# A change to a kernel

A Trainium2 kernel in raw Bass. Each change is traced through the code before it is run; then its result is given, and at the end why.

## The inputs

From the reference program:

~~~python
kernel_name = 'mk_flamingo_gated_d2_seqx_r4_f7f04f'
~~~

The reference program's inputs, by name, type and shape:

~~~text
x: float32 [1, 2048, 256]
ctx_1024: float32 [1, 1601, 256]
mask_BxS2_bf1: bool [1, 1601]
g_xattn: float32 [2]
g_ffn: float32 [2]
L0_xattn_gm: float32 [256]
L0_xattn_bm: float32 [256]
L0_xattn_gl: float32 [256]
L0_xattn_bl: float32 [256]
L0_xattn_Wq: float32 [256, 1024]
L0_xattn_Wk: float32 [256, 1024]
L0_xattn_Wv: float32 [256, 1024]
L0_xattn_Wo: float32 [1024, 256]
L0_ffn_W1: float32 [1024, 256]
L0_ffn_b1: float32 [1024]
L0_ffn_W2: float32 [256, 1024]
L0_ffn_b2: float32 [256]
L0_ffn_scale: float32 []
L1_xattn_Wq: float32 [256, 256]
L1_xattn_bq: float32 [256]
L1_xattn_Wk: float32 [256, 256]
L1_xattn_bk: float32 [256]
L1_xattn_Wv: float32 [256, 256]
L1_xattn_bv: float32 [256]
L1_xattn_Wo: float32 [256, 256]
L1_xattn_bo: float32 [256]
L1_ffn_wqkv: float32 [2, 256, 1536]
L1_ffn_q_scale: float32 [2, 64]
L1_ffn_k_scale: float32 [2, 64]
L1_ffn_wo: float32 [2, 512, 256]
L1_ffn_ln_g: float32 [2, 256]
L1_ffn_ln_b: float32 [2, 256]
L1_ffn_w1: float32 [2, 256, 1364]
L1_ffn_b1: float32 [2, 1364]
L1_ffn_w2: float32 [2, 682, 256]
L1_ffn_b2: float32 [2, 256]
~~~

## The kernel

This version passes the check below. Parts that the changes do not touch are left out, as marked.

~~~python
import numpy as np
import concourse.bass as bass
from concourse import mybir
from contextlib import ExitStack
fp32 = mybir.dt.float32
fp16 = mybir.dt.float16
bf16 = mybir.dt.bfloat16
fp32r = mybir.dt.float32r
int32 = mybir.dt.int32
ALU = mybir.AluOpType
ACT = mybir.ActivationFunctionType
AX = mybir.AxisListType
P = 128
S, D = 2048, 256
CTX = 1601
ST = S // P
CT = -(-CTX // P)
CLAST = CTX - (CT - 1) * P
DK = D // P
EPS = 1e-5
BANK = 512
# ... lines 22 to 29 left out
LEAD = 2
# ... lines 31 to 47 left out
class Memory:
# ... lines 49 to 52 left out
        self.gate = self.sbuf("gate", [P, 4])
        self.mean = self.sbuf("mean", [P, ST])
        self.rstd = self.sbuf("rstd", [P, ST])
        self.PS = ctx.enter_context(nc.psum_tensor("PS", [P, 8, BANK], fp32))
    def sbuf(self, name, shape, dtype=fp32):
        return self.ctx.enter_context(self.nc.sbuf_tensor(name, shape, dtype))
    def sem(self, name):
        self.sems[name] = self.free.pop() if self.free else self.ctx.enter_context(self.nc.semaphore(name))
# ... lines 61 to 85 left out
        sb = lambda n, s, d=fp32: own.enter_context(nc.sbuf_tensor(f"{name}_{n}", s, d))
# ... lines 87 to 137 left out
def layernorm_transposed(nc, m, name, src, dst, dst0, groups, affine=None, twice=False, sems=None, loads=None):
    token_statistics(nc, m, name, src, groups * 4, twice, sems, loads)
    sems = sems or name
    with ExitStack() as own:
        staged = [own.enter_context(nc.sbuf_tensor(f"{name}_staged{i}", [P, 4, D], fp32)) for i in range(2)]
        normed, transposed, moved = m.sem(f"{sems}_normed"), m.sem(f"{sems}_tr"), m.sem(f"{sems}_mv")
        with nc.Block() as block:
            @block.vector
            def _(dve):
                for g in range(groups):
# ... lines 148 to 153 left out
                    last.then_inc(normed, 1)
            @block.scalar
            def _(act):
                for g in range(groups):
                    act.wait_ge(transposed, g + 1)
                    for k in range(DK):
                        out = dst[:, k, g * BANK + dst0:(g + 1) * BANK + dst0]
                        bank = m.PS[:, 2 * g + k, :]
# ... lines 162 to 168 left out
            def _(pe):
                for g in range(groups):
                    pe.wait_ge(normed, g + 1)
# ... lines 172 to 178 left out
        for s, (c0, n) in enumerate(spans):
# ... lines 180 to 193 left out
def context_attention(nc, m, ctx_d, mask_d, valid_d, affines_d, wq_d, wk_d, wv_d, wo_d):
    with ExitStack() as own:
        sb = lambda n, s, d=fp32: own.enter_context(nc.sbuf_tensor(f"a_{n}", s, d))
# ... lines 197 to 200 left out
        with nc.sbuf_tensor("a_ctx", [P, 16, D], fp32) as ctx_tok:
            with ExitStack() as masks:
# ... lines 203 to 205 left out
                with nc.Block() as block:
# ... lines 207 to 221 left out
                    def _(dve):
# ... lines 223 to 232 left out
                        for h in range(2):
                            row = slice(64 * h + 32, 64 * h + 33)
                            nc.vector.tensor_scalar(aux_k[row, 0:LAT0], mask_f[row, :], -MASKED, MASKED,
                                                    ALU.mult, ALU.add)
            layernorm_transposed(nc, m, "a_ctx", ctx_tok, kvT, 0, 4, (aff[:, 0, :], aff[:, 1, :]))
        layernorm_transposed(nc, m, "a_lat", m.X, kvT, LAT0, 4, (aff[:, 2, :], aff[:, 3, :]), twice=True)
        K_hi, K_lo = ([sb(f"K_{part}{e}", [P, KEYS], fp16) for e in range(2)] for part in ("hi", "lo"))
        Q_hi, Q_lo = ([sb(f"Q_{part}{e}", [P, S], fp16) for e in range(2)] for part in ("hi", "lo"))
        V = [sb(f"V{e}", [P, KT, P]) for e in range(2)]
        probs = [sb(f"probs{i}", [P, 2 * BANK]) for i in range(4)]
        prob_sums = [sb(f"prob_sums{i}", [P, 2 * BANK]) for i in range(2)]
        ones = sb("ones", [P, AD])
        wqkv = [sb(f"w{n}", [P, DK, P]) for n in "qkv"]
        wo = sb("wo", [P, D])
        heads_outT = sb("heads_outT", [P, S])
        inverse, half = sb("inverse", [P, BANK]), sb("half", [P, BANK])
        squares = [sb(f"squares{i}", [P, BANK], bf16) for i in range(4)]
        head_ones = sb("head_ones", [P, 32], bf16)
        peaks, top, bound = sb("peaks", [P, 3]), sb("top", [1, 3]), sb("bound", [1, 1])
        passed = sb("passed", [1, 2])
        spans = [(0, 4 * BANK), (4 * BANK, KEYS - 4 * BANK)]
        partial, negated = sb("partial", [P, len(spans), 2, ST]), sb("negated", [P, ST])
        ones_cleared = m.sem("a_ones_cleared")
# ... lines 256 to 263 left out
        NKU, NQU, NVU = -(-KEYS // BANK), S // BANK, -(-KT // 4)
        UNITS, NORMS = NKU + NQU + NVU, NKU + NQU
        CHUNKS = S // BANK
        STEPS = CHUNKS * KT
        MIXES = ST // 2
# ... lines 269 to 281 stand in the diff
        projected, split_hi, unit_free = (m.sem(f"a_{n}") for n in ("projected", "hi", "unit_free"))
        scored, exped, applied, summed = (m.sem(f"a_{n}") for n in ("scored", "exped", "applied", "summed"))
        totalled, inverted, block_out = (m.sem(f"a_{n}") for n in ("totalled", "inverted", "block_out"))
        held = m.sem("a_held")
        halved, heads_done = m.sem("a_halved"), m.sem("a_heads_done")
        mixed, added = (m.sem(f"a_{n}") for n in ("mixed", "added"))
        squared, normed, peaked, peaks_turned, topped, bounded = (
            m.sem(f"a_{n}") for n in ("squared", "normed", "peaked", "peaks_turned", "topped", "bounded"))
# ... lines 290 to 298 left out
        with nc.Block() as block:
            @block.sync
            def _(sp):
                def load_w(i):
                    sp.wait_ge(projected, i * UNITS)
                    for w, w_d in zip(wqkv, (wq_d, wk_d, wv_d)):
                        sp.dma_start(w[:], w_d[ds(i, 1)].rearrange("o p k n -> p (o k) n")).then_inc(w_loaded, 16)
                def load_wo(i):
                    sp.wait_ge(mixed, i * MIXES)
# ... lines 308 to 314 left out
            def _(pe):
                def project(i, u, bank):
                    if u == 0:
                        pe.wait_ge(w_loaded, (i + 1) * 48)
                    if u < NORMS:
                        c0, n = kcols[u] if u < NKU else (LAT0 + (u - NKU) * BANK, BANK)
                        w = wqkv[1] if u < NKU else wqkv[0]
                        for k in range(DK):
                            last = nc.tensor.matmul(m.PS[:, bank, 0:n], w[:, k, :], kvT[:, k, c0:c0 + n],
                                                    start=(k == 0), stop=(k == DK - 1))
                    else:
                        t0 = (u - NORMS) * 4
                        for t in range(t0, min(t0 + 4, KT)):
                            for k in range(DK):
                                last = nc.tensor.matmul(m.PS[:, bank, (t - t0) * P:(t - t0 + 1) * P],
                                                        kvT[:, k, t * P:(t + 1) * P], wqkv[2][:, k, :],
                                                        start=(k == 0), stop=(k == DK - 1))
                    last.then_inc(projected, 1)
                def norm(i, g):
                    pe.wait_ge(squared, i * NORMS + 4 * (g + 1))
                    for j in range(4):
                        u = 4 * g + j
                        n = kcols[u][1] if u < NKU else BANK
                        for r in range(BANK // n):
                            last = nc.tensor.matmul(m.PS[32 * j:32 * j + 32, TOTAL, r * n:(r + 1) * n], head_ones[:],
                                                    squares[j][:, 0:n], start=True, stop=True,
                                                    tile_position=(0, 32 * j))
                    last.then_inc(normed, 1)
                def turn_peaks(i):
                    pe.wait_ge(peaked, (i + 1) * 3)
                    for c in range(3):
                        last = nc.tensor.matmul(m.PS[0:1, TOTAL, c * P:(c + 1) * P], peaks[:, c:c + 1], m.ident[:],
# ... lines 347 to 378 left out
                def total(i, c):
                    pe.wait_ge(summed, i * STEPS + (c + 1) * KT)
                    pe.wait_ge(inverted, (i * CHUNKS + c) * PARTS)
                    for h in range(2):
                        last = nc.tensor.matmul(m.PS[64 * h:64 * h + 64, TOTAL, :], ones[:],
                                                prob_sums[c % 2][:, h * BANK:(h + 1) * BANK], start=True, stop=True)
                    last.then_inc(totalled, 1)
# ... lines 386 to 391 stand in the diff
                                                heads_outT[:, t * P:(t + 1) * P], wo[:], start=True, stop=True)
                    last.then_inc(mixed, 1)
                def maxima(i, e):
                    pe.wait_ge(max_cleared, i + 1)
                    for h in range(2):
                        rows = slice(64 * h, 64 * h + 64)
                        base = (i * 2 + h) * MAX_REDUCED
                        for t in range(ST):
                            queries = slice(t * P, (t + 1) * P)
                            for s, (c0, n) in enumerate(spans):
# ... lines 402 to 415 left out
                def steps(i, e, first, last_pair, guarded):
                    score(i, 0, e, guarded)
                    score(i, 1, e, guarded)
                    if not first:
                        total(i - 1, CHUNKS - 1)
                    for n in range(STEPS):
                        if n + 2 < STEPS:
# ... lines 423 to 441 stand in the diff
                        if n == TURN_AT and not last_pair:
# ... lines 443 to 452 stand in the diff
                    pe.wait_ge(unit_free, (i + 1) * UNITS)
                    with pe.If(bits > SAFE_BITS):
                        maxima(i, e)
                        steps(i, e, first, last_pair, True)
                    with pe.Else():
                        nc.tensor.matmul(m.PS[0:1, 0, 0:1], peaks[:, 0:1], m.ident[:, 0:1], start=True,
                                         stop=True).then_inc(max_scored, 2 * MAX_SCORED)
                        steps(i, e, first, last_pair, False)
                for u in range(UNITS):
                    if u >= 4:
                        pe.wait_ge(unit_free, u - 3)
                    if u == UNITS - 1:
                        pe.wait_ge(bounded, 1)
                    project(0, u, u % 4)
                    if u % 4 == 1 and 4 < u < 16:
                        if u > 5:
                            pe.wait_ge(peaked, u // 4 - 1)
                        norm(0, u // 4 - 1)
                    if u == UNITS - 3:
                        turn_peaks(0)
                pairs(pe, pair)
                total(PAIRS - 1, CHUNKS - 1)
                for u in range(MIXES):
                    if u >= 4:
                        pe.wait_ge(added, (PAIRS - 1) * MIXES + (u - 3))
                    mix(PAIRS - 1, u, u % 4)
            @block.scalar
            def _(act):
                nc.scalar.preload_act_table(ACT.Exp)
                def take_unit(i, u, e, bank):
                    act.wait_ge(projected, i * UNITS + (u + 1))
                    if u < NKU:
                        c0, n = kcols[u]
                        nc.scalar.activation(K_hi[e][:, c0:c0 + n], m.PS[:, bank, 0:n], ACT.Copy).then_inc(split_hi, 1)
                    else:
                        c0 = (u - NKU) * BANK
                        nc.scalar.activation(Q_hi[e][:, c0:c0 + BANK], m.PS[:, bank, :], ACT.Copy,
                                             scale=SCALE).then_inc(split_hi, 1)
                def square(i, u, e):
                    act.wait_ge(split_hi, i * NORMS + (u + 1))
                    act.wait_ge(normed, i * 3 + u // 4)
                    c0, n = kcols[u] if u < NKU else ((u - NKU) * BANK, BANK)
                    hi = K_hi[e] if u < NKU else Q_hi[e]
                    nc.scalar.activation(squares[u % 4][:, 0:n], hi[:, c0:c0 + n], ACT.Square).then_inc(squared, 1)
                def take_half(i, c):
                    act.wait_ge(applied, i * STEPS + (c + 1) * KT)
                    act.wait_ge(block_out, i * CHUNKS + c)
                    nc.scalar.activation(half[:], m.PS[:, PVB, :], ACT.Copy).then_inc(halved, 1)
                def pair(i, e, first, last_pair):
                    for n in range(STEPS):
                        act.wait_ge(scored, i * STEPS + (n + 1))
                        if n >= 4 or not first:
                            act.wait_ge(applied, i * STEPS + (n - 3))
                            act.wait_ge(summed, i * STEPS + (n - 3))
                        b0 = 2 * (n % 2)
                        nc.scalar.activation(probs[n % 4][:], m.PS[:, b0:b0 + 2, :].rearrange("p b c -> p (b c)"),
# ... lines 509 to 518 stand in the diff
                    square(0, u, 0)
                pairs(act, pair)
            @block.vector
            def _(dve):
                def take_unit(i, u, e, bank):
                    if u < NORMS:
                        dve.wait_ge(split_hi, i * NORMS + (u + 1))
                    else:
                        dve.wait_ge(projected, i * UNITS + (u + 1))
                    if u < NKU:
                        c0, n = kcols[u]
                        last = nc.vector.tensor_tensor(K_lo[e][:, c0:c0 + n], m.PS[:, bank, 0:n],
                                                       K_hi[e][:, c0:c0 + n], ALU.subtract)
                    elif u < NORMS:
                        c0 = (u - NKU) * BANK
                        last = nc.vector.scalar_tensor_tensor(
                            out=Q_lo[e][:, c0:c0 + BANK], in0=m.PS[:, bank, :], scalar=SCALE,
                            in1=Q_hi[e][:, c0:c0 + BANK], op0=ALU.mult, op1=ALU.subtract)
                    else:
                        t0 = (u - NORMS) * 4
                        n = min(4, KT - t0)
                        last = nc.vector.tensor_tensor(
                            V[e][:, t0:t0 + n, :], m.PS[:, bank, 0:n * P].rearrange("p (t c) -> p t c", c=P),
                            valid[:, t0:t0 + n].unsqueeze(2).to_broadcast([P, n, P]), ALU.mult)
                    last.then_inc(unit_free, 1)
                def peak(i, g):
                    dve.wait_ge(normed, i * 3 + (g + 1))
                    nc.vector.tensor_reduce(peaks[:, g:g + 1], m.PS[:, TOTAL, :], AX.X, ALU.max).then_inc(peaked, 1)
                def bound_of(i):
# ... lines 548 to 551 left out
                    nc.vector.scalar_tensor_tensor(out=bound[:], in0=top[:, 0:1], scalar=top[:, 1:2],
                                                   in1=top[:, 2:3], op0=ALU.max, op1=ALU.mult).then_inc(bounded, 1)
                def take_heads(i, c):
                    dve.wait_ge(halved, i * CHUNKS + (c + 1))
                    nc.vector.tensor_tensor(heads_outT[:, c * BANK:(c + 1) * BANK], m.PS[:, PVB + 1, :], half[:],
                                            ALU.add).then_inc(block_out, 1)
                def invert(i, c, j):
                    if j < PARTS:
                        dve.wait_ge(totalled, i * CHUNKS + (c + 1))
                        part = slice(j * P, (j + 1) * P)
                        nc.vector.reciprocal(inverse[:, part], m.PS[:, TOTAL, part]).then_inc(inverted, 1)
                        return
                    dve.wait_ge(inverted, (i * CHUNKS + (c + 1)) * PARTS)
                    dve.wait_ge(block_out, i * CHUNKS + (c + 1))
                    heads = heads_outT[:, c * BANK:(c + 1) * BANK]
                    nc.vector.tensor_tensor(heads, heads, inverse[:], ALU.mult).then_inc(heads_done, 1)
                def add(i, u, bank):
                    dve.wait_ge(mixed, i * MIXES + (u + 1))
                    x = m.X[:, 2 * u:2 * u + 2, :].rearrange("p t d -> p (t d)")
                    nc.vector.scalar_tensor_tensor(out=x, in0=m.PS[:, bank, :], scalar=m.gate[:, 0:1], in1=x,
                                                   op0=ALU.mult, op1=ALU.add).then_inc(added, 1)
                def accumulate(i, n):
# ... lines 574 to 580 left out
                    if s < CT:
                        nc.vector.scalar_tensor_tensor(out=sums, in0=new, scalar=valid[:, s:s + 1], in1=sums,
                                                       op0=ALU.mult, op1=ALU.add).then_inc(summed, 1)
                    else:
                        nc.vector.tensor_tensor(sums, sums, new, ALU.add).then_inc(summed, 1)
                def pair(i, e, first, last_pair):
# ... lines 587 to 598 left out
                    for n in range(STEPS):
# ... lines 600 to 602 left out
                        if n in INVERT_AT:
                            c, j = INVERT_AT[n]
                            if c < CHUNKS - 1:
                                if c == 2 and j == 0 and not last_pair:
                                    dve.wait_ge(bounded, i + 2)
                                invert(i, c, j)
# ... lines 609 to 617 stand in the diff
                            bound_of(i + 1)
                    take_heads(i, CHUNKS - 1)
                for u in range(UNITS):
                    if u == UNITS - 1:
                        dve.wait_ge(bounded, 1)
                    take_unit(0, u, 0, u % 4)
                    if u % 4 == 1 and 4 < u < 16:
                        peak(0, u // 4 - 1)
                    if u == UNITS - 3:
# ... lines 627 to 634 left out
def lora_ffn(nc, m, w1_d, b1_d, w2_d, b2_d, scale_d):
    with ExitStack() as own:
        sb = lambda n, s, d=fp32: own.enter_context(nc.sbuf_tensor(f"b_{n}", s, d))
# ... lines 638 to 648 left out
        first, rows = sb("first", [P, D]), sb("rows", [1, 16, D])
        outer, updated = m.sem("b_outer"), m.sem("b_updated")
        with nc.Block() as block:
            @block.sync
            def _(sp):
                sp.wait_ge(first_done, 1)
                sp.dma_start(rows[:], first[1:17, :]).then_inc(rows_in, 16)
            @block.vector
            def _(dve):
# ... lines 658 to 660 left out
                for u in range(8):
# ... lines 662 to 664 left out
                    nc.vector.scalar_tensor_tensor(out=w, in0=m.PS[:, u, :], scalar=scale[:], in1=w,
                                                   op0=ALU.mult, op1=ALU.add).then_inc(updated, 1)
# ... lines 667 to 687 left out
        hidden_hi, hidden_lo = ([sb(f"hidden_{part}{i}", [P, HT, BANK]) for i in range(2)] for part in ("hi", "lo"))
# ... lines 689 to 691 left out
        CH = S // BANK
        up, acted, down, biased, added = (m.sem(f"b_{n}") for n in ("up", "acted", "down", "biased", "added"))
# ... lines 694 to 778 left out
def add_projected(nc, m, name, src, w, bias, gate):
    with ExitStack() as own:
        sb = lambda n, s, d=fp32: own.enter_context(nc.sbuf_tensor(f"{name}_{n}", s, d))
        srcT = sb("srcT", [P, DK, S])
        biased_sum = [sb(f"sum{i}", [P, BANK]) for i in range(2)]
        turned, moved, mixed, biased, added = (m.sem(f"{name}_{n}") for n in
# ... lines 785 to 821 left out
def narrow_attention(nc, m, ctxT_d, wq_d, wk_d, wv_d, wo_d, bqk_d, bv_d, bo_d, q_parts, k_parts):
    SCALE = CH_D ** -0.5
    with ExitStack() as own:
        sb = lambda n, s, d=fp32: own.enter_context(nc.sbuf_tensor(f"c_{n}", s, d))
# ... lines 826 to 828 left out
        with ExitStack() as inner:
# ... lines 830 to 832 left out
            with ExitStack() as proj:
                sp_ = lambda n, s, d=fp32: proj.enter_context(nc.sbuf_tensor(f"c_{n}", s, d))
# ... lines 835 to 838 left out
                hi = [sp_("qh", [P, 2, S], fp16), sp_("kh", [P, 2, CTX], fp16)]
# ... lines 840 to 852 left out
                units = [(qk, j, c0, min(BANK, n - c0)) for qk, n in ((1, CTX), (0, S)) for j in range(2)
# ... lines 854 to 857 left out
                squares = [sp_("q_squares", [P, 2, S], bf16), sp_("k_squares", [P, 2, CTX], bf16)]
                head_ones = sp_("head_ones", [P, 2, 32], bf16)
                peaks, top = sp_("peaks", [P, 2]), sp_("top", [1, 2])
                squared, normed, peaked, peaks_turned, topped = (
                    m.sem(f"c_{n}") for n in ("squared", "lengths", "peaked", "peaks_turned", "topped"))
                ones_set = m.sem("c_ones_set")
                with nc.Block() as block:
# ... lines 865 to 873 left out
                    def _(pe):
# ... lines 875 to 883 left out
                        for v in range(NV):
# ... lines 885 to 888 left out
                            if v == 2:
                                pe.wait_ge(ones_set, 1)
                                pe.wait_ge(squared, NU)
                                for qk, n in ((1, CTX), (0, S)):
                                    for c in range(4):
                                        c0 = min(c * BANK, n - BANK)
# ... lines 895 to 973 left out
            turned, inverted, normed, values_in = (m.sem(f"c_{n}") for n in ("turned", "inverted", "normed", "values_in"))
            krows = lambda t: P if t % CT < CT - 1 else CLAST
            with nc.Block() as block:
# ... lines 977 to 1000 left out
                def _(pe):
# ... lines 1002 to 1017 left out
                    def pair(i, first=False):
                        def score(n):
                            t, hp = n // 2, n % 2
                            e, r, c0 = t // CT, krows(t), t % CT * P
# ... lines 1022 to 1124 left out
LH, LD = 8, 64
INNER = LH * LD
HID = 682
GT = -(-HID // P)
DEPTH = 2
V_RING, K_RING, Z_RING = 6, 4, 3
SCORE_BANK, QK_BANK, V_BANK, OUT_BANK = 3, 0, 2, 7
# ... lines 1132 to 1137 left out
def windowed_attention(nc, m, name, Z, t, w, l, s):
    base = l * ST
    with ExitStack() as own:
        sb = lambda n, sh, d=fp32: own.enter_context(nc.sbuf_tensor(f"{name}_{n}", sh, d))
# ... lines 1142 to 1145 left out
        squares = sb("squares", [P, 16, LD])
# ... lines 1147 to 1156 left out
        def after(engine, sem, count):
            if count > 0:
                engine.wait_ge(s[sem], count)
        with nc.Block() as block:
# ... lines 1161 to 1169 left out
            def _(pe):
                def score(w):
# ... lines 1172 to 1174 left out
                    for c in range(4):
                        for e in range(2):
                            rows = slice(64 * e, 64 * e + 64)
                            bank, at = SCORE_BANK + c // 2 * 2 + e, c % 2 * 2 * P
# ... lines 1179 to 1225 left out
                def mix(w):
                    after(pe, "out_moved", base + w + 1)
                    for c in range(4):
                        last = nc.tensor.matmul(m.PS[:, SCORE_BANK + 3, 0:D], heads_outT[:, c, :], wo[:, c, :],
                                                start=(c == 0), stop=(c == 3))
                    last.then_inc(s["mixed"], 1)
                def turn_probs(w, g):
# ... lines 1233 to 1237 left out
                    for p in range(4):
                        for kt in range(2):
                            at = (p % 2 * 2 + kt) * P
# ... lines 1241 to 1243 left out
                def apply(w, g):
# ... lines 1245 to 1249 left out
                    for p in range(4):
                        h = HEAD_AT[4 * g + p]
                        at = h % 4 * (LD + 1)
# ... lines 1253 to 1281 left out
            def _(act):
# ... lines 1283 to 1297 left out
                def move_input(w):
                    after(act, "in_turned", base + w + 1)
                    x, bank = zw[w % Z_RING], m.PS[:, OUT_BANK, 0:DK * P]
# ... lines 1301 to 1306 left out
                def square(w):
                    after(act, "qk_projected", base + w + 1)
                    after(act, "summed", base + w)
                    nc.scalar.activation(squares[:].rearrange("p h d -> p (h d)"),
                                         m.PS[:, QK_BANK:QK_BANK + 2, :].rearrange("p b c -> p (b c)"),
                                         ACT.Square).then_inc(s["squared"], 1)
# ... lines 1313 to 1321 left out
                def root(w):
                    after(act, "summed", base + w + 1)
                    nc.scalar.activation(norms[:, 1, :], norms[:, 0, :], ACT.Sqrt).then_inc(s["rooted"], 1)
# ... lines 1325 to 1347 left out
            def _(dve):
# ... lines 1349 to 1355 left out
                def make_unit(w):
# ... lines 1357 to 1361 left out
                    dve.wait_ge(s["inverted"], base + w + 1)
# ... lines 1363 to 1367 left out
                def normalize(w):
# ... lines 1369 to 1377 left out
                    last.then_inc(s["normed"], 1)
                def mask(w, g):
# ... lines 1380 to 1382 left out
                    nc.vector.tensor_tensor(
                        scores[:, 4 * g:4 * g + 4, :],
                        m.PS[:, SCORE_BANK + 2 * g:SCORE_BANK + 2 * g + 2, :].rearrange("p b (e n) -> p (b e) n", e=2),
                        masks[:, kind:kind + 1, :].to_broadcast([P, 4, 2 * P]), ALU.add).then_inc(s["masked"], 1)
# ... lines 1387 to 1399 left out
                def add(w):
                    after(dve, "mixed", base + w + 1)
                    nc.vector.tensor_tensor(Z[:, w, :], Z[:, w, :], m.PS[:, SCORE_BANK + 3, 0:D],
                                            ALU.add).then_inc(s["added"], 1)
                def sum_squares(w):
                    after(dve, "squared", base + w + 1)
                    after(dve, "clipped", base + w)
                    nc.vector.tensor_reduce(norms[:, 0, :], squares[:], AX.X, ALU.add).then_inc(s["summed"], 1)
                def rotate(w):
# ... lines 1409 to 1411 left out
                    nc.vector.tensor_tensor(rotated[w % 2][:], straight[:].rearrange("p q h d -> p (q h d)"),
                                            crossed[:].rearrange("p q h a d -> p (q h a d)"),
                                            ALU.add).then_inc(s["rotated"], 1)
# ... lines 1415 to 1454 left out
                for w in range(ST):
                    cross(w)
LN_PARTS = ("shifted", "shift_moved", "first_half", "counted", "step", "root_wanted", "root_done", "staged", "h_turned",
            "h_moved", "h_hi", "h_split")
# ... lines 1459 to 1465 stand in the diff
        sb = lambda n, sh, d=fp32: own.enter_context(nc.sbuf_tensor(f"{name}_{n}", sh, d))
        w1, w2 = sb("w1", [P, DK, 2, GT, P]), sb("w2", [P, GT, D])
        b1, b2, aff = sb("b1", [P, 2, GT]), sb("b2", [P, 2, D]), sb("aff", [P, 2, DK])
        w1_hi, w2_hi = sb("w1_hi", [P, DK, 2, GT, P]), sb("w2_hi", [P, GT, D])
        w1_lo, w2_lo = sb("w1_lo", [P, DK, 2, GT, P]), sb("w2_lo", [P, GT, D])
        shifted = [sb(f"shifted{i}", [P, 4, D]) for i in range(2)]
# ... lines 1472 to 1474 left out
        hT_hi, hT_lo = ([sb(f"hT_{part}{i}", [P, DK, BANK]) for i in range(2)] for part in ("hi", "lo"))
        hidden = [sb(f"hidden{i}", [P, BANK]) for i in range(2)]
        hidden_hi, hidden_lo = ([sb(f"hidden_{part}{i}", [P, GT, BANK]) for i in range(2)] for part in ("hi", "lo"))
        gelus = [sb(f"gelu{i}", [P, BANK]) for i in range(2)]
        out_b = [sb(f"out{i}", [P, BANK]) for i in range(2)]
        def after(engine, sem, count):
            if count > 0:
                engine.wait_ge(s[sem], count)
        with nc.Block() as block:
# ... lines 1484 to 1489 left out
            @block.gpsimd
            def _(pool):
                def copy_first_half(c):
# ... lines 1493 to 1502 stand in the diff
                    copy_first_half(c)
# ... lines 1504 to 1514 stand in the diff
                    for k in range(DK):
                        for j in range(4):
                            last = nc.tensor.transpose(m.PS[:, H_BANK + k, j * P:(j + 1) * P],
                                                       shifted[c % 2][:, j, k * P:(k + 1) * P], m.ident[:])
                    last.then_inc(s["h_turned"], 1)
                def raise_tiles(c, tiles):
                    pe.wait_ge(s["h_split"], base + c + 1)
                    for t in tiles:
                        pe.wait_ge(s["w1_split"], l * GT + t + 1)
                        after(pe, "gated", (base + c) * GT + t - 1)
# ... lines 1525 to 1530 left out
                def lower(c):
                    pe.wait_ge(s["w2_split"], l + 1)
                    for u in range(2):
                        pe.wait_ge(s["hidden_split"], (base + c + 1) * GT)
                        after(pe, "biased", (base + c) * 2)
                        for t in range(2):
                            tokens = slice((2 * u + t) * P, (2 * u + t + 1) * P)
                            for h in range(GT):
                                last = split_matmul(nc, m.PS[:, DOWN_BANK + u, t * D:(t + 1) * D],
                                                    (hidden_hi[c % 2][:, h, tokens], hidden_lo[c % 2][:, h, tokens]),
# ... lines 1541 to 1564 stand in the diff
                    nc.scalar.activation(work[:, 7, :], work[:, 6, :], ACT.Sqrt).then_inc(s["root_done"], 1)
                def move_h(c):
                    act.wait_ge(s["h_turned"], base + c + 1)
                    after(act, "h_split", base + c)
                    for k in range(DK):
                        last = nc.scalar.activation(hT[:, k, :], m.PS[:, H_BANK + k, :], ACT.Identity,
                                                    scale=aff[:, 0, k:k + 1], bias=aff[:, 1, k:k + 1])
                    last.then_inc(s["h_moved"], 1)
                def gelu(c, t):
                    act.wait_ge(s["up"], (base + c) * (2 * GT) + 2 * t + 1)
                    after(act, "gated", (base + c) * GT + t - 1)
# ... lines 1576 to 1599 stand in the diff
                def chain(ins):
                    steps[0] += 1
                    ins.then_inc(s["step"], 1)
                    dve.wait_ge(s["step"], l * CH * LN_STEPS + steps[0])
                def statistics(c):
                    dve.wait_ge(s["shift_moved"], base + c + 1)
                    dve.wait_ge(s["first_half"], base + c + 1)
                    for j in range(4):
                        last = nc.vector.bn_stats(stats[:, j, :], shifted[c % 2][:, j, :])
                    chain(last)
                    me, mo, qe, qo = stats[:, :, 1], stats[:, :, 4], stats[:, :, 2], stats[:, :, 5]
                    nc.vector.tensor_tensor(work[:, 0, :], me, mo, ALU.add)
                    nc.vector.tensor_tensor(work[:, 1, :], me, mo, ALU.subtract)
                    nc.vector.tensor_tensor(work[:, 2, :], qe, qo, ALU.add)
                    chain(nc.vector.memset(work[:, 3, :], EPS))
                    nc.vector.tensor_scalar(mean[:], work[:, 0, :], 0.5, None, ALU.mult)
                    nc.vector.scalar_tensor_tensor(out=work[:, 4, :], in0=work[:, 1, :], scalar=0.25,
                                                   in1=work[:, 1, :], op0=ALU.mult, op1=ALU.mult)
                    chain(nc.vector.scalar_tensor_tensor(out=work[:, 5, :], in0=work[:, 2, :], scalar=1.0 / D,
                                                         in1=work[:, 3, :], op0=ALU.mult, op1=ALU.add))
                    nc.vector.tensor_tensor(work[:, 6, :], work[:, 4, :], work[:, 5, :],
                                            ALU.add).then_inc(s["root_wanted"], 1)
                def stage(c):
                    dve.wait_ge(s["root_done"], base + c + 1)
                    chain(nc.vector.reciprocal(rstd[:], work[:, 7, :]))
                    for j in range(4):
                        x = shifted[c % 2][:, j, :]
                        last = nc.vector.tensor_scalar(x, x, mean[:, j:j + 1], rstd[:, j:j + 1], ALU.subtract, ALU.mult)
                    last.then_inc(s["staged"], 1)
                def split_h(c):
                    dve.wait_ge(s["h_moved"], base + c + 1)
# ... lines 1631 to 1634 left out
                def gate(c, t):
                    n = (base + c) * GT + t
                    dve.wait_ge(s["up"], 2 * n + 2)
                    dve.wait_ge(s["acted"], n + 1)
                    after(dve, "hidden_split", n - 1)
                    nc.vector.scalar_tensor_tensor(out=hidden[t % 2][:], in0=m.PS[:, 2 * (t % 2), :], scalar=b1[:, 0, t:t + 1],
                                                   in1=gelus[t % 2][:], op0=ALU.add, op1=ALU.mult).then_inc(s["gated"], 1)
                    dve.wait_ge(s["gated"], n + 1)
                    if t == 0:
                        after(dve, "down", (base + c - 1) * 2)
                    take_hi(nc.vector, hidden_hi[c % 2][:, t, :], hidden[t % 2][:]).then_inc(s["hid_hi"], 1)
                    dve.wait_ge(s["hid_hi"], n + 1)
                    take_lo(nc.vector, hidden_lo[c % 2][:, t, :], hidden[t % 2][:],
                            hidden_hi[c % 2][:, t, :]).then_inc(s["hidden_split"], 1)
                def output(c):
                    for u in range(2):
# ... lines 1651 to 1653 left out
                        nc.vector.tensor_tensor(out_b[u][:], m.PS[:, DOWN_BANK + u, :], b2[:].rearrange("p t d -> p (t d)"),
                                                ALU.add).then_inc(s["biased"], 1)
                        dve.wait_ge(s["biased"], n + 1)
                        z = Z[:, 4 * c + 2 * u:4 * c + 2 * u + 2, :].rearrange("p t d -> p (t d)")
                        nc.vector.tensor_tensor(z, z, out_b[u][:], ALU.add).then_inc(s["f_added"], 1)
                dve.wait_ge(s["w1_in"], 48 * (l + 1))
                take_hi(nc.vector, w1_hi[:], w1[:]).then_inc(s["w1_hi"], 1)
                statistics(0)
                stage(0)
# ... lines 1663 to 1678 stand in the diff
                        gate(c, t)
# ... lines 1680 to 1685 stand in the diff
    token_statistics(nc, m, "d_ln", m.X, ST)
    m.give_back("a_")
    s = {n: m.sem(f"d_{n}") for n in ATTENTION_SIGNALS + FFN_SIGNALS}
    with nc.sbuf_tensor("Z", [P, ST, D], fp32) as Z, nc.sbuf_tensor("shift", [P, 2, P], fp32) as shift:
        shift_cleared = m.sem("d_shift_cleared")
        with nc.Block() as block:
# ... lines 1692 to 1697 left out
            def _(pool):
                nc.gpsimd.memset(shift[:], 0.0).then_inc(shift_cleared, 1)
# ... lines 1700 to 1706 left out
        with nc.Block() as block:
            @block.vector
            def _(dve):
                for c in range(4):
                    x = m.X[:, 4 * c:4 * c + 4, :].rearrange("p t d -> p (t d)")
                    nc.vector.scalar_tensor_tensor(out=x, in0=Z[:, 4 * c:4 * c + 4, :].rearrange("p t d -> p (t d)"),
                                                   scalar=m.gate[:, 3:4], in1=x, op0=ALU.mult,
                                                   op1=ALU.add).then_inc(mixed_in, 1)
# ... lines 1715 to 1740 left out
    base = ((half + f(0.4 * LD)) / f(1.4 * LD)).astype(f)
# ... lines 1742 to 1797 left out
~~~

## The check

Each version is built for the chip and then run in the instruction-level simulator with its race detector on. The run must end, and the outputs must be finite and agree with the reference within bounds. A version can fail by a data race, a semaphore race, a deadlock, NaN or inf, wrong values, a read of memory that it has not written, or a refusal by the build. The simulator fills memory that was never written with NaN and refuses most reads of bytes that still belong to an earlier tile. The race detector takes semaphore waits and drains, with what follows from them, as order. Queue order serves between TensorE's matmuls and transposes, except in the row-tile case below; on another engine it does not order a compute instruction's write after an earlier compute instruction's read, whatever the distance. It also counts as data races, when nothing orders them, two engines on one PSUM bank and 32-partition quadrant, reads included; two matmuls from different row tiles of one tiling mode into one bank and quadrant; and two Pool instructions in which different Q7 cores both read or both write the same 16 partitions, the cores being counted from each operand's start partition. A wait on an engine's compute instruction covers its earlier compute instructions. Most reads of SBUF or PSUM bytes last written under another tensor's name are refused, padding included.

## Change 1, to the kernel above

~~~diff
--- before.py
+++ after.py
@@ -269,13 +269,14 @@
         SCALE = AD ** -0.5
         PVB, TOTAL, UNIT = 4, 6, 7
         PARTS = 4
-        MIX_AT = {8 + 2 * u: u for u in range(MIXES)}
-        UNIT_AT = {n: u for u, n in enumerate((24, 28, 32, 36, 40, 44, 48, 52, 57, 61, 65, 69, 73, 77, 80, 83, 86, 90, 94, 98))}
-        SQUARE_AT = {n + 2: u for n, u in UNIT_AT.items() if u < NORMS}
+        MIX_AT = {8: (0, 1), 11: (2, 3), 14: (4, 5), 17: (6, 7)}
+        UNIT_AT = {21: (0, 1), 25: (2, 3), 30: (4,), 37: (5,), 42: (6, 7), 47: (8, 9), 51: (10,), 55: (11,), 59: (12,),
+                   66: (13,), 70: (14,), 75: (15, 16), 80: (17, 18), 88: (19,)}
+        SQUARE_AT = {n + 2: units for n, units in UNIT_AT.items() if units[0] < NORMS}
         TOTAL_AT = {30: 0, 59: 1, 88: 2}
         INVERT_AT = {n + 1 + j: (c, j) for n, c in TOTAL_AT.items() for j in range(PARTS + 1)}
-        NORM_AT = {42: 0, 55: 1, 72: 2}
-        TURN_AT = 76
+        NORM_AT = {37: 0, 51: 1, 66: 2}
+        TURN_AT = 70
         INVERT_AT.update({1 + j: (CHUNKS - 1, j) for j in range(PARTS + 1)})
         TAKE_AT = {(c + 1) * KT + 1: c for c in range(CHUNKS - 1)}
         w_loaded, wo_loaded = m.sem("a_w_loaded"), m.sem("a_wo_loaded")
@@ -386,6 +387,7 @@
                 def mix(i, u, bank):
                     if u == 0:
                         pe.wait_ge(wo_loaded, (i + 1) * 16)
+                    if u < 2:
                         pe.wait_ge(heads_done, (i + 1) * CHUNKS)
                     for t in (2 * u, 2 * u + 1):
                         last = nc.tensor.matmul(m.PS[:, bank, (t % 2) * D:(t % 2 + 1) * D],
@@ -423,19 +425,25 @@
                             score(i, n + 2, e, guarded)
                         apply(i, n, e, first)
                         if n in MIX_AT and not first:
-                            u = MIX_AT[n]
-                            if u:
-                                pe.wait_ge(added, (i - 1) * MIXES + u)
-                            mix(i - 1, u, UNIT)
+                            for u, bank in zip(MIX_AT[n], (UNIT, TOTAL)):
+                                if u > 1:
+                                    pe.wait_ge(added, (i - 1) * MIXES + u - 1)
+                                mix(i - 1, u, bank)
                         if n in UNIT_AT and not last_pair:
-                            u = UNIT_AT[n]
-                            if u:
-                                pe.wait_ge(unit_free, (i + 1) * UNITS + u)
-                            elif not first:
-                                pe.wait_ge(added, i * MIXES)
-                            project(i + 1, u, UNIT)
+                            for u, bank in zip(UNIT_AT[n], (UNIT, TOTAL)):
+                                if bank == TOTAL:
+                                    pe.wait_ge(inverted, (i * CHUNKS + sum(at < n for at in TOTAL_AT)) * PARTS)
+                                    pe.wait_ge(peaked, (i + 1) * 3 + sum(at < n for at in NORM_AT))
+                                    if n > TURN_AT:
+                                        pe.wait_ge(bounded, i + 2)
+                                if u > 1:
+                                    pe.wait_ge(unit_free, (i + 1) * UNITS + sum(len(units) for at, units in UNIT_AT.items() if at < n))
+                                elif not first:
+                                    pe.wait_ge(added, i * MIXES - 1 + u)
+                                project(i + 1, u, bank)
                         if n in NORM_AT and not last_pair:
                             g = NORM_AT[n]
+                            pe.wait_ge(unit_free, (i + 1) * UNITS + sum(len(units) for at, units in UNIT_AT.items() if at < n))
                             pe.wait_ge(peaked, (i + 1) * 3 + g)
                             pe.wait_ge(inverted, (i * CHUNKS + sum(at < n for at in TOTAL_AT)) * PARTS)
                             norm(i + 1, g)
@@ -443,10 +451,12 @@
                             turn_peaks(i + 1)
                         if n in TOTAL_AT:
                             c = TOTAL_AT[n]
-                            if not last_pair and c:
-                                pe.wait_ge(peaked, (i + 1) * 3 + sum(at < n for at in NORM_AT))
-                            if not last_pair and c == 2:
-                                pe.wait_ge(bounded, i + 2)
+                            if not last_pair:
+                                pe.wait_ge(unit_free, (i + 1) * UNITS + sum(len(units) for at, units in UNIT_AT.items() if at < n))
+                                if c:
+                                    pe.wait_ge(peaked, (i + 1) * 3 + sum(at < n for at in NORM_AT))
+                                if c == 2:
+                                    pe.wait_ge(bounded, i + 2)
                             total(i, c)
                 def pair(i, e, first, last_pair):
                     bits = pe.value_load(bound[0:1, 0:1].bitcast(int32))
@@ -509,10 +519,12 @@
                                              ACT.Exp).then_inc(exped, 1)
                         if n in TAKE_AT:
                             take_half(i, TAKE_AT[n])
-                        if n - 2 in UNIT_AT and not last_pair and UNIT_AT[n - 2] < NORMS:
-                            take_unit(i + 1, UNIT_AT[n - 2], 1 - e, UNIT)
+                        if n - 2 in UNIT_AT and not last_pair and UNIT_AT[n - 2][0] < NORMS:
+                            for u, bank in zip(UNIT_AT[n - 2], (UNIT, TOTAL)):
+                                take_unit(i + 1, u, 1 - e, bank)
                         if n - 2 in SQUARE_AT and not last_pair:
-                            square(i + 1, SQUARE_AT[n - 2], 1 - e)
+                            for u in SQUARE_AT[n - 2]:
+                                square(i + 1, u, 1 - e)
                     take_half(i, CHUNKS - 1)
                 for u in range(NORMS):
                     take_unit(0, u, 0, u % 4)
@@ -609,9 +621,11 @@
                             elif not first:
                                 invert(i - 1, c, j)
                         if n - 2 in MIX_AT and not first:
-                            add(i - 1, MIX_AT[n - 2], UNIT)
+                            for u, bank in zip(MIX_AT[n - 2], (UNIT, TOTAL)):
+                                add(i - 1, u, bank)
                         if n - 2 in UNIT_AT and not last_pair:
-                            take_unit(i + 1, UNIT_AT[n - 2], 1 - e, UNIT)
+                            for u, bank in zip(UNIT_AT[n - 2], (UNIT, TOTAL)):
+                                take_unit(i + 1, u, 1 - e, bank)
                         if n - 2 in NORM_AT and not last_pair:
                             peak(i + 1, NORM_AT[n - 2])
                         if n - 2 == TURN_AT and not last_pair:
@@ -1459,7 +1473,7 @@
 FFN_SIGNALS = LN_PARTS + ("up", "acted", "gated", "hid_hi", "hidden_split", "down", "biased", "f_added", "w1_in", "w2_in",
                           "w1_hi", "w1_split", "w2_hi", "w2_split")
 CH = S // BANK
-SHIFT_BANK, H_BANK, DOWN_BANK = 6, 6, 4
+SHIFT_BANKS, H_BANK, DOWN_BANK = (6, 5, 6, 6), 6, 4
 def shifted_ffn(nc, m, name, Z, shift, w, l, s):
     base = l * CH
     with ExitStack() as own:
@@ -1493,10 +1507,10 @@
                     after(pool, "h_turned", base + c - 1)
                     nc.gpsimd.tensor_copy(shifted[c % 2][:, :, 0:P], Z[:, 4 * c:4 * c + 4, 0:P]).then_inc(s["first_half"], 1)
                 copy_first_half(0)
+                copy_first_half(1)
                 pool.wait_ge(s["w1_hi"], l + 1)
                 for t in range(GT):
                     take_lo(nc.gpsimd, w1_lo[:, :, :, t, :], w1[:, :, :, t, :], w1_hi[:, :, :, t, :]).then_inc(s["w1_split"], 1)
-                copy_first_half(1)
                 pool.wait_ge(s["w2_hi"], l + 1)
                 take_lo(nc.gpsimd, w2_lo[:], w2[:], w2_hi[:]).then_inc(s["w2_split"], 1)
                 for c in range(2, CH):
@@ -1504,11 +1518,12 @@
             @block.tensor
             def _(pe):
                 def shift_half(c):
-                    after(pe, "h_moved", base + c)
-                    nc.tensor.matmul(m.PS[:, SHIFT_BANK, :], shift[:, 0, :], Z[:, 4 * c:4 * c + 4, P:D],
+                    if c > 1:
+                        after(pe, "h_moved", base + c)
+                    nc.tensor.matmul(m.PS[:, SHIFT_BANKS[c], :], shift[:, 0, :], Z[:, 4 * c:4 * c + 4, P:D],
                                      start=True, stop=False)
                     first = 1 if c == 0 else 0
-                    nc.tensor.matmul(m.PS[:, SHIFT_BANK, first * P:BANK], shift[:, 1, :],
+                    nc.tensor.matmul(m.PS[:, SHIFT_BANKS[c], first * P:BANK], shift[:, 1, :],
                                      Z[:, 4 * c + first - 1:4 * c + 3, P:D], start=False, stop=True).then_inc(s["shifted"], 1)
                 def turn_h(c):
                     pe.wait_ge(s["staged"], base + c + 1)
@@ -1541,24 +1556,27 @@
                                                     (w2_hi[:, h, :], w2_lo[:, h, :]), h == 0, h == GT - 1)
                         last.then_inc(s["down"], 1)
                 shift_half(0)
+                shift_half(1)
                 turn_h(0)
                 raise_tiles(0, range(LEAD))
                 for c in range(CH):
-                    if c + 1 < CH:
-                        shift_half(c + 1)
                     raise_tiles(c, range(LEAD, GT - 2))
-                    if c + 1 < CH:
-                        turn_h(c + 1)
+                    if c == 0:
+                        turn_h(1)
                     raise_tiles(c, range(GT - 2, GT))
                     if c + 1 < CH:
                         raise_tiles(c + 1, range(LEAD))
+                    if c + 2 < CH:
+                        shift_half(c + 2)
                     lower(c)
+                    if c + 2 < CH:
+                        turn_h(c + 2)
             @block.scalar
             def _(act):
                 def move_shifted(c):
                     after(act, "h_turned", base + c - 1)
                     act.wait_ge(s["shifted"], base + c + 1)
-                    nc.scalar.activation(shifted[c % 2][:, :, P:D], m.PS[:, SHIFT_BANK, :].rearrange("p (j n) -> p j n", n=P),
+                    nc.scalar.activation(shifted[c % 2][:, :, P:D], m.PS[:, SHIFT_BANKS[c], :].rearrange("p (j n) -> p j n", n=P),
                                          ACT.Copy).then_inc(s["shift_moved"], 1)
                 def root(c):
                     act.wait_ge(s["root_wanted"], base + c + 1)
@@ -1576,24 +1594,27 @@
                     nc.scalar.activation(gelus[t % 2][:], m.PS[:, 2 * (t % 2) + 1, :], ACT.Gelu,
                                          bias=b1[:, 1, t:t + 1]).then_inc(s["acted"], 1)
                 move_shifted(0)
+                move_shifted(1)
                 root(0)
                 act.wait_ge(s["w1_in"], 48 * (l + 1))
                 move_h(0)
+                root(1)
                 for t in range(LEAD):
                     gelu(0, t)
                 for c in range(CH):
-                    if c + 1 < CH:
-                        move_shifted(c + 1)
-                        root(c + 1)
                     for t in range(LEAD, GT - 2):
                         gelu(c, t)
-                    if c + 1 < CH:
-                        move_h(c + 1)
+                    if c == 0:
+                        move_h(1)
                     for t in range(GT - 2, GT):
                         gelu(c, t)
                     if c + 1 < CH:
                         for t in range(LEAD):
                             gelu(c + 1, t)
+                    if c + 2 < CH:
+                        move_shifted(c + 2)
+                        root(c + 2)
+                        move_h(c + 2)
             @block.vector
             def _(dve):
                 steps = [0]
@@ -1663,16 +1684,13 @@
                 dve.wait_ge(s["w2_in"], 32 * (l + 1))
                 take_hi(nc.vector, w2_hi[:], w2[:]).then_inc(s["w2_hi"], 1)
                 split_h(0)
+                statistics(1)
+                stage(1)
                 for t in range(LEAD):
                     gate(0, t)
                 for c in range(CH):
-                    if c + 1 < CH:
-                        statistics(c + 1)
-                    for t in range(LEAD, GT - 3):
+                    for t in range(LEAD, GT - 2):
                         gate(c, t)
-                    if c + 1 < CH:
-                        stage(c + 1)
-                    gate(c, GT - 3)
                     if c + 1 < CH:
                         split_h(c + 1)
                     for t in range(GT - 2, GT):
@@ -1680,6 +1698,9 @@
                     if c + 1 < CH:
                         for t in range(LEAD):
                             gate(c + 1, t)
+                    if c + 2 < CH:
+                        statistics(c + 2)
+                        stage(c + 2)
                     output(c)
 LN_STEPS = 4
 def local_transformer(nc, m, tables, layers, out_d):
~~~

### Trace

1. Inventory, in the diff's order.
 - Tables: `MIX_AT`, `UNIT_AT` and `SQUARE_AT` now hold tuples; `NORM_AT` becomes 37/51/66 and `TURN_AT` 70.
 - `mix`: the `heads_done` wait extends to u = 1.
 - PE `steps`: mixes and projections alternate over banks UNIT (7) and TOTAL (6), with waits on `added`, `unit_free`, `inverted`, `peaked`, `bounded`; `norm` gains a `unit_free` wait.
 - PE total: gains a `unit_free` wait.
 - ACT `pair`: loops `take_unit` and `square` over the tuples.
 - DVE `pair`: loops `add` and `take_unit` over the tuples.
 - FFN: `SHIFT_BANKS` (6, 5, 6, 6); the Pool copy of half 1 moves earlier; shift, turn, move, root, statistics and stage of chunk c+2 move to the end of iteration c.

2. Constants. CT = ceil(1601/128) = 13. `NKU` depends on KEYS and `NVU` on KT, whose lines are left out. The old `UNIT_AT` has 20 entries, and `NQU` = 4. With KT = CT + ST = 29, NKU = 8, NVU = 8, UNITS = 20, NORMS = 12, STEPS = 116, which agrees with `TOTAL_AT` 30/59/88 and with `TAKE_AT`. The new tuples count 2+2+1+1+2+2+1+1+1+1+1+2+2+1 = 20, so no unit is lost. The mixes number 8.

3. Bank TOTAL in the first trip of pair 0. Could `project(1, 1, TOTAL)` at n = 21 overwrite something still being read? It waits `inverted >= 0` and `peaked >= 3`; the prologue's turned peaks in that bank were consumed before `bounded >= 1`, for which PE waits at `u == UNITS - 1`. No total has been issued yet in pair 0. At n = 25, units 2 and 3 wait `unit_free >= 20 + 2`, so DVE has read both banks. DVE's key and query takes wait `split_hi`, so ACT and DVE do not read one bank together. Those accesses are ordered.

4. Mixes in TOTAL (later pairs). At n = 8, u = 0 and u = 1 both wait `heads_done >= (i+1)*CHUNKS`, and `heads_done` follows `inverted` for the last chunk, so DVE's reads of TOTAL are over. At n = 11, u = 2 waits `added >= (i-1)*8 + 1` and u = 3 waits `+ 2`; these are the previous users of banks 7 and 6. That closes.

5. Total against units. At n = 30, unit 4 is alone and lands in UNIT. `total(i, 0)` waits `unit_free >= (i+1)*20 + 4`, which covers unit 3 in TOTAL. At n = 42 the second unit, 7, waits `inverted >= (i*4 + 1)*4`, the inversions at DVE n = 31..34, and `peaked >= (i+1)*3 + 1`. These waits are well placed.

6. Squares against norms: the ring `squares[u % 4]` has four slots, and `square(i, u, e)` holds `act.wait_ge(normed, i * 3 + u // 4)`. With the new tables, when does ACT reach each square, and when does PE reach the norm that frees it? Keys of `SQUARE_AT` are n + 2, and ACT tests `if n - 2 in SQUARE_AT`, so a unit issued at n is squared at ACT trip n + 4.
 - Units 0, 1: issued 21, squared 25. Units 2, 3: issued 25, squared 29.
 - Unit 4: issued 30, squared 34. Unit 5: 37, squared 41. Units 6, 7: 42, squared 46.
 - Units 8, 9: 47, squared 51. Unit 10: 55. Unit 11: 59.
 Norms at PE: g = 0 at 37, g = 1 at 51, g = 2 at 66.

7. Unit 4 by hand in pair 0. At trip 34 ACT calls `square(1, 4, 1 - e)`, which waits `normed >= 1*3 + 4//4 = 4`. The prologue supplies 3 through `norm(0, 0..2)`. The fourth increment comes only from `norm(1, 0)`, at PE trip 37. Can PE get to trip 37 while ACT stands in trip 34?

8. ACT at trip 34 has issued exponentials 0..34, so `exped` stops at 35. In trip 35, PE runs `score(i, 37, ...)` and then `apply(i, 35, e, first)`. The bodies of score and apply are left out. Yet apply(35) consumes `probs[35 % 4]`, the output of ACT's trip 35, and score 37 writes the banks `b0 = 2 * (n % 2)` that exponential 35 must read first. The semaphore for both is `exped`, incremented only by the exponential. So PE cannot leave trip 35 before `exped` reaches 36, and that exponential stands behind the blocked `square` in ACT's queue, which the Trainium skill describes as strict FIFO.

9. Does the cycle close? ACT trip 34 waits for norm 0 (PE trip 37); PE trip 35 waits for ACT trip 35. A run-ahead by PE cannot help: score leads by two, but norm stands after `apply(i, 37)`. Neither moves. DVE offers no increment of `normed`; only `last.then_inc(normed, 1)` in `norm` does. The control-flow branch chosen (`guarded` or not) changes nothing, since both call `steps`.

10. The old tables as a check of this reading: unit 4 was issued at 40 and squared at 44, while norm 0 stood at 42, so PE needed only exponentials up to 42. Unit 8 squared at 61, norm 1 at 55. Both orders were live. In the new tables unit 8 is squared at 51 with norm 1 at 51: exponential 51 precedes the square, so PE's trip 51 can finish. Only unit 4 was moved three trips in front of its norm.

11. Is the path reached? It needs `not last_pair`. The code for `first` and `last_pair` and the loop `pairs(...)` imply several pairs, and weights are loaded as `w_d[ds(i, 1)]`. Pair 0 with a successor therefore meets trip 34.

12. Remaining places, briefly. FFN: `shift_half(1)` uses bank 5, next written by `lower(0)`, which needs hidden splits that follow `shift_moved` through chunk 0's and chunk 1's chains; `shift_half(2)` in bank 6 waits `h_moved >= base + 2`. ACT's `root(1)` after `move_h(0)` matches DVE's `statistics(1)` after `split_h(0)`. PE's `turn_h(1)` waits `staged`, which DVE issues before its gates. Pool's earlier `copy_first_half(1)` has no wait for c = 1 in the first layer and reads Z already present. No new cycle shows there.

13. Weighing. Every access before trip 34 of pair 0 is ordered by the printed waits, so no race is forecast to come first. The wait of `square` for unit 4 on a norm three trips later is met on every schedule and is not a matter of timing. The forecast is a hang in the first pair of the context attention.

Verdict before the run: it deadlocks (chance of passing: 4 in 100).

### Result

The version deadlocked.

~~~text
DeadlockException: Deadlock detected!
simulate(): machine quiescent with 6 timeline(s) still parked — deadlock:
  Core 0: PE waits for ACT, ACT waits for PE.
  The program has branches, so an instruction said to be still to come may never run.
  Core 0: PE is stuck at I-5420 (EventSemaphore, just before kernel.py:365): a_exped (Sem126) is 35 and must be >= 36. ACT I-28612 (Activation, kernel.py:518) would add 1, but comes 2 instructions after I-28608, where ACT is stuck; 460 more instructions would add to it.
  Core 0: ACT is stuck at I-28608 (Activation, kernel.py:506): a_normed (Sem138) is 3 and must be >= 4. PE I-5489 (Matmult, kernel.py:340) would add 1, but comes 61 instructions after I-5420, where PE is stuck; 78 more instructions would add to it.
  Core 0: PL is stuck at I-34168 (EventSemaphore): barrier_Pool_Activation_PE_DVE_SP_gather (Sem96) is 0 and must be >= 4. SP I-34165 (Drain, just before kernel.py:657) would add 1, but comes 11 instructions after I-46043, where SP is stuck; 71 more instructions would add to it.
  Core 0: DVE is stuck at I-31430 (EventSemaphore, just before kernel.py:594): a_exped (Sem126) is 35 and must be >= 36. ACT I-28612 (Activation, kernel.py:518) would add 1, but comes 2 instructions after I-28608, where ACT is stuck; 460 more instructions would add to it.
  Core 0: SP is stuck at I-46043 (FusedRegOps, just before kernel.py:306): a_projected (Sem122) is 25 and must be >= 40. PE I-5481 (Matmult, kernel.py:324) would add 1, but comes 55 instructions after I-5420, where PE is stuck; 158 more instructions would add to it.
~~~

## Trying a fix

Steps 7 to 9 found this cycle. The message's `a_normed` 3, needing 4, is ACT's `square` of unit 4 at trip 34; `a_exped` 35, needing 36, holds PE in trip 35, before `norm` at 37. Repair: issue unit 4 at 33, so its square follows exponential 37; norm and total stay put.

~~~diff
--- before.py
+++ after.py
@@ -271,5 +271,5 @@
         PARTS = 4
         MIX_AT = {8: (0, 1), 11: (2, 3), 14: (4, 5), 17: (6, 7)}
-        UNIT_AT = {21: (0, 1), 25: (2, 3), 30: (4,), 37: (5,), 42: (6, 7), 47: (8, 9), 51: (10,), 55: (11,), 59: (12,),
+        UNIT_AT = {21: (0, 1), 25: (2, 3), 33: (4,), 37: (5,), 42: (6, 7), 47: (8, 9), 51: (10,), 55: (11,), 59: (12,),
                    66: (13,), 70: (14,), 75: (15, 16), 80: (17, 18), 88: (19,)}
         SQUARE_AT = {n + 2: units for n, units in UNIT_AT.items() if units[0] < NORMS}
~~~

ACT issues exponential 37 before the square of unit 4, so PE can reach norm 0 in trip 37. Takes of unit 4 move to trip 35, before unit 5 and the norm, whose `unit_free` counts remain 24 and 25 in pair 0. Total 0 still waits for 24. Units 8 and 9 are squared in trip 51 after its exponential, as norm 1 needs. The remaining risk is a fault in the FFN reordering that the hang hid. Chance of passing: 85 in 100.

The patched version passed the check.

The pass confirms that issuing unit 4 at 33 cures the cycle: its square now follows exponential 37, and every printed wait is kept. It gives up only three trips of the advance from 40. The forecast's "whose `unit_free` counts remain 24 and 25" is wrong: unit 5 and the norm both wait for 25, and 24 belongs to unit 4. The FFN hunks passed with the rest, not alone; the patched version was not run on a chip.

## Why change 1 failed

The rule comes from the code's own semaphores, with ACT a strict FIFO as the skill page gives it: a wait is live only if the engine that signals it can get there without work queued behind the wait. The old tables met it, as each group's first square came after the norm that frees its slot. The reuse wait itself was not at fault, and the repair leaves it as it was.

A chip would hang as well (not run).

The trace in hindsight. The forecast was right. Steps 6 to 8 decided it. Step 8 inferred an `exped` wait in left-out `score` or `apply`; the message confirms that PE waits there, but the printed code does not show which of the two holds it. Step 2 inferred the tile counts; the message's wait for 40 agrees with 20 units a pair. Step 11 inferred a successor pair, which the message confirms. Step 12 on the FFN, and step 13's claim that earlier accesses are ordered, partly rest on left-out lines; the patched version leaves the FFN part of the change untouched and passed.

To carry over. When a schedule table moves work earlier in software-pipelined queues, compare each buffer-reuse wait's trip with the trip that signals it, and check that the signalling engine does not need later work from the waiting queue.
